# A change to a kernel

A Trainium2 kernel in raw Bass. Each change is traced through the code before it is run; then its result is given, and at the end why.

## The inputs

From the reference program:

~~~python
kernel_name = 'mk_xattn_ffn_d1_seqx_r8_7ddd89'
~~~

The reference program's inputs, by name, type and shape:

~~~text
x: float32 [64, 64, 256]
ctx_1024: float32 [64, 64, 128]
L0_xattn_Wq: float32 [256, 256]
L0_xattn_bq: float32 [256]
L0_xattn_Wk: float32 [128, 256]
L0_xattn_bk: float32 [256]
L0_xattn_Wv: float32 [128, 256]
L0_xattn_bv: float32 [256]
L0_xattn_Wkv_dca: float32 [128, 512]
L0_xattn_bkv_dca: float32 [512]
L0_xattn_qn_w: float32 [16]
L0_xattn_qn_b: float32 [16]
L0_xattn_kn_w: float32 [16]
L0_xattn_kn_b: float32 [16]
L0_xattn_kn_dca_w: float32 [16]
L0_xattn_kn_dca_b: float32 [16]
L0_xattn_Wo: float32 [256, 256]
L0_xattn_bo: float32 [256]
L0_ffn_router_weight: float32 [16, 256]
L0_ffn_e_bias: float32 [16]
L0_ffn_w_up: float32 [16, 256, 128]
L0_ffn_w_down: float32 [16, 128, 256]
L0_ffn_shared_up: float32 [256, 512]
L0_ffn_shared_down: float32 [512, 256]
~~~

## The kernel

This version passes the check below. Parts that the changes do not touch are left out, as marked.

~~~python
import math
from contextlib import ExitStack
import concourse.bass as bass
from concourse import mybir
F32 = mybir.dt.float32
I32 = mybir.dt.int32
ALU = mybir.AluOpType
ACT = mybir.ActivationFunctionType
AX = mybir.AxisListType
P = 128
NB, SQ, D = 64, 64, 256
SK, KD = 64, 128
DCA = 16
SM = SK - DCA
H = 16
HD = D // H
# ... lines 17 to 20 left out
NG, GSZ = 4, 4
# ... lines 22 to 36 stand in the diff
SLOTS = SLOT_TILES * P
KC = D // P
# ... lines 39 to 43 left out
GSTEPS = TT // (2 * GT)
# ... lines 45 to 51 stand in the diff
    def __init__(self, eng, sem, per_step, step):
        self.eng, self.sem, self.per, self.n = eng, sem, per_step, 0
# ... lines 54 to 64 left out
def xattn_moe(nc, x, ctx, Wq, bq, Wk, bk, Wv, bv, Wkvd, bkvd, qn_w, qn_b, kn_w, kn_b, kd_w, kd_b, Wo, bo,
              router, e_bias, w_up, w_down, sh_up, sh_down, out):
    stack = ExitStack()
    with stack:
        def sb(name, shape, dt=F32):
            return stack.enter_context(nc.sbuf_tensor(name, shape, dt))
        def sem(name):
            return stack.enter_context(nc.semaphore(name))
        ps = stack.enter_context(nc.psum_tensor("ps", [P, 8, 512], F32))
# ... lines 74 to 82 stand in the diff
        ident = sb("ident", [P, P])
        tri = sb("tri", [P, P])
        ones = sb("ones", [P, P])
# ... lines 86 to 91 stand in the diff
        wo_sb = sb("wo_sb", [P, KC, D])
# ... lines 93 to 97 left out
        router_sb = sb("router_sb", [P, KC, E])
# ... lines 99 to 106 stand in the diff
        ln_eps = sb("ln_eps", [P, 4, 2])
# ... lines 108 to 110 left out
        X2 = sb("X2", [P, PAIRS, D])
        XN2 = sb("XN2", [P, PAIRS, D])
        logits = sb("logits", [P, PAIRS, E])
        xT_ch = sb("xT_ch", [P, 2, KC, SCH])
        kdT = sb("kdT", [P, PAIRS, SETS, DCA])
# ... lines 116 to 125 left out
        packed = sb("packed", [1, 2 * HSTEPS])
# ... lines 127 to 134 stand in the diff
        etmp = routing_part(512, 512).rearrange("p (t e) -> p t e", e=E)
# ... lines 136 to 142 left out
        loop_stack = ExitStack()
# ... lines 144 to 155 stand in the diff
        var = sbl("var", [P, 72])
        root = sbl("root", [P, 72])
# ... lines 158 to 164 stand in the diff
        ctx_parts = sbl("ctx_parts", [P, 2, H, 2, HD])
# ... lines 166 to 172 stand in the diff
        mv = sbl("mv", [P, 4, 2])
        shift = sbl("shift", [P, 2])
        rst_d = sbl("rst_d", [P, 4, 2 * DT * H])
        bias_cols = sbl("bias_cols", [P, 4, P])
        y_d = X2[:, 0:DT, :].rearrange("p n (c d) -> p (n c) d", c=2)
        yT_d = X2[:, DT:2 * DT, :].rearrange("p n (c d) -> p (n c) d", c=2)
# ... lines 179 to 192 stand in the diff
        up_sb = sb("up_sb", [P, E, KC, MI])
# ... lines 194 to 212 left out
        s_zero = sem("slots_zeroed")
        s_const = sem("constants_ready")
        s_prep = sem("weights_prepared")
# ... lines 216 to 218 left out
        s_bcol = sem("bias_columns_ready")
# ... lines 220 to 226 stand in the diff
        s_xst = sem("first_layernorm_stats")
        s_var = sem("variances_gathered")
        s_hv = sem("head_variances")
# ... lines 230 to 236 left out
        s_yT_ps = sem("yT_in_psum")
# ... lines 238 to 244 left out
        s_vp = sem("v_ready")
# ... lines 246 to 251 left out
        s_qT_ps = sem("qT_in_psum")
# ... lines 253 to 262 stand in the diff
        s_rsum = sem("inverse_sums_ready")
        s_pT_ps = sem("probsT_in_psum")
        s_pT = sem("probsT_ready")
        s_pv_ps = sem("probs_v_in_psum")
        s_norm = sem("ctx_parts_ready")
# ... lines 268 to 272 left out
        s_xn2 = sem("xn2_ready")
        s_x2T_ps = sem("xn2T_in_psum")
# ... lines 275 to 281 stand in the diff
        d_yT = sem("dca_yT_ready")
        d_kv_ps = sem("dca_kv_in_psum")
        d_k = sem("dca_k_ready")
        d_v = sem("dca_v_ready")
# ... lines 286 to 288 left out
        d_seed = sem("dca_root_seeds")
# ... lines 290 to 296 stand in the diff
        s_r = sem("shared_relu_ready")
# ... lines 298 to 334 left out
        def root_error(dve, v, t):
            return dve.scalar_tensor_tensor(t, t, -0.5, v, ALU.mult, ALU.mult)
        def root_better(dve, r, t):
            return dve.scalar_tensor_tensor(r, t, 1.5, r, ALU.add, ALU.mult)
# ... lines 339 to 344 stand in the diff
            return not isinstance(g, int) or g >= n
# ... lines 346 to 358 left out
        dca_kv_bank = [bank[n] for n in (4, 0, 5, 1, 2, 6, 7, 3)]
# ... lines 360 to 364 left out
        def _(sp):
            sp.dma_start(wkvd_sb[:, :], Wkvd).then_inc(s_wd, 16)
            sp.dma_start(bkvd_sb[:, :], all_rows(bkvd)).then_inc(s_wd, 16)
            for u in range(8):
                sp.dma_start(y_d[u * DCA:(u + 1) * DCA, :, :],
                             ctx[8 * u:8 * u + 8, SM:SK, :].rearrange("n k d -> k n d")).then_inc(d_in, 16)
            def load_x(g):
                if g >= XBUF:
                    sp.wait_ge(s_xbo, g - XBUF + 1)
# ... lines 374 to 383 stand in the diff
                sp.dma_start(ln_in[i:i + 1, :].rearrange("a (r d) -> a r d", d=HD),
                             row1(v).unsqueeze(1).to_broadcast([1, P // HD, HD])).then_inc(s_wl, 16)
            for c, v in enumerate((bk, bv)):
                sp.dma_start(ln_in[6 + c:7 + c, :].rearrange("a (h d) -> a h d", d=HD),
                             row1(v).rearrange("a (h t d) -> a t h d", t=2, d=HD)[:, 1, :, :]).then_inc(s_wl, 16)
            sp.dma_start(ln_in[8:10, :], bkvd.rearrange("(t c p) -> t c p", t=2, c=KC)[1]).then_inc(s_wl, 16)
            sp.dma_start(router_in[:, :], router).then_inc(s_wl, 16)
            for k in range(KC):
# ... lines 392 to 457 stand in the diff
            def tiles(dram, n):
# ... lines 459 to 504 left out
        def _(pool):
# ... lines 506 to 511 left out
            pool.affine_select(out=tri[:, :], in_=zeros[:, 0:P], compare_op=ALU.is_gt, fill=-1.0, base=0,
                               pattern=[[1, P]], channel_multiplier=-1).then_inc(s_const, 1)
            pool.affine_select(out=eighth[:, :], in_=ones[:, 0:8], compare_op=ALU.is_ge, fill=0.0, base=0,
                               pattern=[[-16, 8]], channel_multiplier=1).then_inc(s_const, 1)
            pool.wait_ge(s_const, 6)
            pool.affine_select(out=eighth[:, :], in_=eighth[:, :], compare_op=ALU.is_ge, fill=0.0, base=15,
# ... lines 518 to 523 stand in the diff
            pool.memset(minus[:, :], -1.0).then_inc(s_const, 1)
            pool.memset(log_seed[:, :], math.log(SEED)).then_inc(s_const, 1)
# ... lines 526 to 538 stand in the diff
                pool.memset(digit[:, :, j:j + 1], float(E ** j)).then_inc(s_iota, 1)
            pool.iota(desc[:, :, :], pattern=[[-1, E]], base=E, channel_multiplier=0,
                      allow_small_or_imprecise_dtypes=True).then_inc(s_iota, 1)
            def add_bo(g):
# ... lines 543 to 549 stand in the diff
                v, r, t = var[:, 4:72], root[:, 4:72], root_t[:, :]
                n = N_RT * (b + 1)
                pool.wait_ge(s_seed, b + 2)
                pool.tensor_tensor(shift[:, :], var[:, 2:4], minus[:, :], ALU.mult).then_inc(s_nw, 1)
# ... lines 554 to 559 left out
                pool.tensor_tensor(r, r, t, ALU.mult).then_inc(s_nw, 1)
                pool.wait_ge(s_nw, n + 5)
                pool.tensor_tensor(shift[:, :], shift[:, :], root[:, 6:8], ALU.mult).then_inc(s_nw, 1)
# ... lines 563 to 571 stand in the diff
                    pool.wait_ge(s_qT_ps, g)
                pool.tensor_tensor(qn[:, :, :].rearrange("p u (h d) -> p (u h) d", d=HD),
                                   q_sb[:, :, :].rearrange("p u (h d) -> p (u h) d", d=HD),
                                   root[:, 40:72].unsqueeze(2).to_broadcast([P, 32, HD]), ALU.mult)\
                    .then_inc(s_qn, 1)
            def add_ctx(g, u):
# ... lines 578 to 580 left out
                pool.tensor_tensor(ctx_sb[:, u, :].rearrange("p (h d) -> p h d", d=HD), ctx_parts[:, u, :, 0, :],
                                   ctx_parts[:, u, :, 1, :], ALU.add).then_inc(s_ctx, 1)
# ... lines 583 to 593 stand in the diff
            def step(i):
# ... lines 595 to 603 left out
                if active(i - 2):
                    for u in range(2):
# ... lines 606 to 613 stand in the diff
                    for k in range(2):
                        pool.indirect_dma_start(slot_x[f][:, :],
                                                bass.IndirectOffsetOnAxis(ap=slot_i[:, k, t:t + 1], axis=0),
                                                XN2[:, t, :], None).then_inc(s_scat[f], 16)
# ... lines 618 to 642 left out
        def _(act):
            def evac(dst, src):
                return act.activation(dst, src, ACT.Copy)
            def copy_yT(g):
# ... lines 647 to 653 stand in the diff
                if g >= 1:
                    act.wait_ge(s_q_ps, g)
# ... lines 656 to 667 stand in the diff
                    act.wait_ge(s_hv, N_HV * (b + 1))
                act.activation(log_var[:, :], var[:, 4:72], ACT.Ln).then_inc(s_ln, 1)
# ... lines 670 to 674 left out
                act.activation(root[:, 4:72], log_var[:, :], ACT.Exp, bias=log_seed[:, 0:1], scale=-0.5)\
# ... lines 676 to 692 stand in the diff
                act.activation(sq[:, 1, :, 0:HD], q_sb[:, :, :].rearrange("p u (h d) -> p (u h) d", d=HD),
# ... lines 694 to 708 stand in the diff
                act.wait_ge(s_sub, 2 * g + (u + 1))
                act.activation(probs[:, u, :, :], probs[:, u, :, :], ACT.Exp, scale=SCALE).then_inc(s_exp, 1)
# ... lines 711 to 730 left out
            def copy_dca_kT():
                for t in range(DT):
                    act.wait_ge(d_kT_ps, t + 1)
                    act.activation(kdT[:, :, :, :].rearrange("p (u t) s k -> p t u s k", t=DT)[:, t, :, :, :],
                                   dca_bank[t].rearrange("p (s u k) -> p u s k", s=SETS, u=8), ACT.Identity,
                                   bias=ln_col[:, 5:6], scale=ln_col[:, 4:5]).then_inc(d_kT, 1)
# ... lines 737 to 776 left out
# ... lines 777 to 796 stand in the diff
                        .then_inc(d_sq, 1)
            act.wait_ge(s_prep_ps, 1)
            evac(ln_col[:, :], bank[2][:, 0:10]).then_inc(s_col, 1)
# ... lines 800 to 818 left out
            def shared_step(i):
                for j in range(2):
                    for m in range(NM):
# ... lines 822 to 827 left out
# ... lines 828 to 834 stand in the diff
# ... lines 835 to 873 left out
        def _(pe):
# ... lines 875 to 895 left out
            pe.wait_ge(d_v, 5)
            pe.transpose(bank[2][:, 0:10], ln_in[:, :], ident[0:10, 0:10])
            for k in range(KC):
                last = pe.transpose(bank[2][:, 16 + k * E:16 + (k + 1) * E], router_in[:, k * P:(k + 1) * P],
# ... lines 900 to 910 stand in the diff
# ... lines 911 to 917 left out
            def project_q(g):
# ... lines 919 to 921 left out
                for u in range(2):
                    for k in range(KC):
                        last = pe.matmul(bank[1][:, u * D:(u + 1) * D], xnT[:, u, k, :], wq_sb[:, k, :],
                                         start=(k == 0), stop=(k == KC - 1))
# ... lines 926 to 935 stand in the diff
                pe.wait_ge(s_k, g + 1)
# ... lines 937 to 952 stand in the diff
# ... lines 953 to 959 left out
            def scores(g, u):
# ... lines 961 to 964 left out
# ... lines 965 to 976 stand in the diff
# ... lines 977 to 987 left out
                for n in range(HP):
                    last = pe.transpose(probsT_ps[u][:, n // 4, (n % 4) * P:(n % 4 + 1) * P], flat[:, n * P:(n + 1) * P],
                                        ident[:, :])
# ... lines 991 to 1009 stand in the diff
# ... lines 1010 to 1025 left out
            def transpose_xn2(g):
                pe.wait_ge(s_xn2, g + 1)
                if active(g + 1):
                    pe.wait_ge(s_norm, 2 * g + 3)
# ... lines 1030 to 1036 stand in the diff
                if active(g + 5):
# ... lines 1038 to 1200 left out
        def _(dve):
# ... lines 1202 to 1231 left out
            def gather_vars(b):
# ... lines 1233 to 1238 left out
                dve.tensor_tensor(var[:, 0:8].rearrange("p (s t) -> p t s", s=2), mv[:, :, :], ln_eps[:, :, :],
# ... lines 1240 to 1246 stand in the diff
                dve.wait_ge(s_q_ps, g + 1)
# ... lines 1248 to 1254 left out
            def copy_k(g):
# ... lines 1256 to 1264 stand in the diff
            def score_max(g, u):
                dve.wait_ge(s_s_ps, 2 * g + (u + 1))
                for c, (lo, hi) in enumerate(parts):
                    dve.tensor_reduce(pmax[:, u, c, :], score_cols[:, :, lo:hi], AX.X, ALU.max).then_inc(s_max, 1)
# ... lines 1269 to 1276 left out
            def normalise_ctx(g, u):
# ... lines 1278 to 1291 stand in the diff
                rows = X2[:, 2 * g:2 * g + 2, :]
                dve.tensor_tensor(rows, bank[0].rearrange("p (u n) -> p u n", u=2), rows, ALU.add).then_inc(s_x2, 1)
            def step(i):
# ... lines 1295 to 1314 left out
                if active(i - 1):
# ... lines 1316 to 1322 stand in the diff
            dve.wait_ge(s_wq, 16 * 3)
# ... lines 1324 to 1340 left out
            for n in range(2):
                dve.wait_ge(d_sq, n + 1)
                cols = slice(n * DT * H, (n + 1) * DT * H)
                k = ch.done(dve.tensor_reduce(rst_d[:, 3, cols], sq_d[:, n * DT:(n + 1) * DT, :]
                                              .rearrange("p n (h d) -> p (n h) d", d=HD), AX.X, ALU.add))
# ... lines 1346 to 1353 stand in the diff
            v, r, t = rst_d[:, 0, :], rst_d[:, 1, :], rst_d[:, 3, :]
# ... lines 1355 to 1400 left out
            def place(f, ch):
# ... lines 1402 to 1409 left out
                src, dsts, step, cur = cnt, [tmp, third], 1, 0
                dve.wait_ge(s_cnt, f + 1)
                while step < TT:
                    dst = dsts[cur % 2]
                    ch.done(dve.tensor_copy(dst[:, 0:step, :], src[:, 0:step, :]))
                    link(dve.tensor_tensor(dst[:, step:, :], src[:, step:, :], src[:, 0:TT - step, :], ALU.add))
                    src, step, cur = dst, 2 * step, cur + 1
# ... lines 1417 to 1557 left out
~~~

## The check

Each version is built for the chip and then run in the instruction-level simulator with its race detector on. The run must end, and the outputs must be finite and agree with the reference within bounds. A version can fail by a data race, a semaphore race, a deadlock, NaN or inf, wrong values, a read of memory that it has not written, or a refusal by the build. The simulator fills memory that was never written with NaN and refuses most reads of bytes that still belong to an earlier tile.

## Change 1, to the kernel above

~~~diff
--- before.py
+++ after.py
@@ -22,15 +22,16 @@
 PAIRS = NB // 2
 GROUPS = PAIRS // 2
 SETS = H // 4
-MR = 2 * SM
 CW = 4 * SK
-PVW = 2 * (2 * HD + 2)
-VROW = H // 2 * PVW
+HW = 2 * HD + 2
+VBUF = 3
+VROWS = 4 * (H // 2) * HW
+N_VZ = 8
 N_HV, N_RT = 2, 6
 HP = H // 2
 TT = PAIRS // 2
 SLOT_TILES = 48
-N_CONST = 15
+N_CONST = 16
 DT = PAIRS // 8
 UNROLL = 4
 GT = 2
@@ -45,7 +46,7 @@
 COMBINE = HSTEPS + 1
 SH_FIRST = NCH // 4
 BIG = 1e30
-XBUF = 3
+XBUF = 4
 SEED = 0.5 ** (1 / 3)
 NEWTON = 1.5 / SEED
 class Chain:
@@ -74,9 +75,7 @@
         bank = [ps[:, n, :] for n in range(8)]
         score_ps = ps[:, 2:4, :].rearrange("p r n -> p (r n)")
         probsT_ps = [ps[:, 4:6, :], ps[:, 0:2, :]]
-        pv_ps = [ps[:, 6:8, 0:4 * PVW], ps[:, 0:2, 0:4 * PVW]]
-        v_dram = nc.dram_tensor("v_dram", [GROUPS, 2, SK, 2, 2, VROW], F32, kind="Internal").ap()
-        v_dca_rows = v_dram.rearrange("(v w) q r b u n -> w b u q v r n", w=2)
+        pv_ps = [ps[:, 6:8, 0:HP * HW], ps[:, 0:2, 0:HP * HW]]
         xn2T_dram = nc.dram_tensor("xn2T_dram", [KC, P, NB * SQ], F32, kind="Internal").ap()
         slot_x = [nc.dram_tensor(f"slot_x{f}", [SLOTS, D], F32, kind="Internal").ap() for f in range(2)]
         slot_y = [nc.dram_tensor(f"slot_y{f}", [SLOTS, D], F32, kind="Internal").ap() for f in range(2)]
@@ -86,6 +85,7 @@
         zeros = sb("zeros", [P, D])
         eighth = sb("eighth", [P, 8])
         quad = sb("quad", [P, 4])
+        half = sb("half", [P, 2])
         wq_sb = sb("wq_sb", [P, KC, D])
         wkv_sb = sb("wkv_sb", [P, 2 * D])
         wkvd_sb = sb("wkvd_sb", [P, 2 * D])
@@ -99,8 +99,8 @@
         ebias_sb = sb("ebias_sb", [P, E])
         ln_in = sb("ln_in", [10, P])
         ln_col = sb("ln_col", [P, 10])
-        k_w4 = sb("k_w4", [P, 4])
-        k_b4 = sb("k_b4", [P, 4])
+        k_w2 = sb("k_w2", [P, 2])
+        k_b2 = sb("k_b2", [P, 2])
         su_sb = sb("su_sb", [P, KC, SI])
         sd_sb = sb("sd_sb", [P, SI // P, D])
         wmean = sb("wmean", [P, 7, H])
@@ -127,8 +127,10 @@
         packed_i = sb("packed_i", [1, HSTEPS, 2], I32)
         experts_i = sb("experts_i", [1, STEPS], I32)
         desc = sb("desc", [P, 1, E])
-        v_aug = sb("v_aug", [P, 2, 2, 2, VROW])
-        routing = v_aug[:, :, :, :, :].rearrange("p a b u n -> p (a b u n)")
+        v_rows = sb("v_rows", [P, 3968])
+        routing = v_rows[:, :]
+        v_aug = v_rows[:, 0:VBUF * VROWS].rearrange("p (v u b n e) -> p v u b n e", v=VBUF, u=2, b=2, e=HW)
+        v_cols = v_rows[:, 0:VBUF * VROWS].rearrange("p (m e) -> p m e", e=HW)
         def routing_part(first, n):
             return routing[:, first:first + n]
         sel = routing_part(0, 512).rearrange("p (t e) -> p t e", e=E)
@@ -144,12 +146,12 @@
         def sbl(name, shape, dt=F32):
             return loop_stack.enter_context(nc.sbuf_tensor(name, shape, dt))
         x_in = sbl("x_in", [P, XBUF, 2, D])
-        y_in = sbl("y_in", [P, 2, KD])
+        y_in = sbl("y_in", [P, 2, 2, KD])
         xnT = sbl("xnT", [P, 2, KC, P])
-        yT = sbl("yT", [P, 2, P])
+        yT = sbl("yT", [P, 2, 2, SK])
         q_sb = sbl("q_sb", [P, 2, D])
         k_sb = sbl("k_sb", [P, 2, D])
-        v_pad = sbl("v_pad", [P, 2 * (2 * VROW + PVW // 2)])
+        v_d = sbl("v_d", [P, 2 * DT, D])
         sq = sbl("sq", [P, 2, 2 * H, HD + 1])
         qn = sbl("qn", [P, 2, D])
         kn = sbl("kn", [P, 2 * D])
@@ -158,7 +160,7 @@
         root_t = sbl("root_t", [P, 68])
         log_var = sbl("log_var", [P, 68])
         qT = sbl("qT", [P, 2, KC, P])
-        k_bd = sbl("k_bd", [P, 2, SETS, 4, SK])
+        k_bd = sbl("k_bd", [P, 2, 2, SETS, 2, SK])
         probs = sbl("probs", [P, 2, H, SK])
         pmax = sbl("pmax", [P, 2, 2, H])
         prec = sbl("prec", [P, 2, H, 2])
@@ -166,7 +168,6 @@
         ctx_sb = sbl("ctx_sb", [P, 2, D])
         probsT = sbl("probsT", [P, 2, 2, 512])
         ctxT = sbl("ctxT", [P, 2, KC, P])
-        xn2 = sbl("xn2", [P, 2, D])
         xn2T = sbl("xn2T", [P, KC, 2, P])
         bn = sbl("bn", [P, 2, 6])
         bn2 = sbl("bn2", [P, 2, 6])
@@ -179,14 +180,8 @@
         k_d = XN2[:, 0:2 * DT, :]
         sq_d = XN2[:, 2 * DT:4 * DT, :]
         kn_d = XN2[:, 4 * DT:6 * DT, :].rearrange("p (t b) d -> p t b d", b=2)
-        v_stage = [routing.rearrange("p (q n e) -> p q n e", q=2, n=DT),
-                   X2[:, 2 * DT:2 * DT + 4 * VROW // 128, :].rearrange("p n d -> p (n d)")[:, 0:2 * DT * VROW]
-                   .rearrange("p (q n e) -> p q n e", q=2, n=DT)]
         wkv_heads = wkv_sb[:, :].rearrange("p (h t d) -> p t h d", t=2, d=HD)
         key_bias = bkv_sb[:, :].rearrange("p (h t d) -> p t h d", t=2, d=HD)[:, 0, :, :]
-        v_pad_rows = v_pad[:, 0:4 * VROW].rearrange("p (q n) -> p q n", q=2)
-        v_pad_heads = v_pad[:, :].rearrange("p (q n) -> p q n", q=2)[:, :, 0:2 * VROW]\
-            .rearrange("p q (h e) -> p q h e", e=PVW)
         loop_stack.close()
         relu = sb("relu", [P, 2, SCH])
         hid = sb("hid", [P, 2, SI // P, SCH])
@@ -220,7 +215,7 @@
         s_bo_ps = sem("bias_through_wo_in_psum")
         s_bo = sem("output_bias_ready")
         s_x = [sem(f"x_loaded{n}") for n in range(XBUF)]
-        s_y_in = sem("context_loaded")
+        s_y_in = [sem(f"context_loaded{n}") for n in range(2)]
         s_ch = sem("setup_chain")
         s_centred = sem("weights_centred")
         s_bn = sem("first_layernorm_sums")
@@ -253,10 +248,8 @@
         s_kbd = sem("k_main_blocks_ready")
         s_kbdd = sem("k_dca_blocks_ready")
         s_qT = sem("qT_ready")
-        s_vz = sem("v_padding_zeroed")
-        s_v1 = sem("v_padding_ready")
-        s_vst = sem("v_rows_stored")
-        s_v = [sem(f"v_rows_placed{n}") for n in range(2)]
+        s_vz = sem("v_buffers_prepared")
+        s_v = [sem(f"dca_v_placed{n}") for n in range(VBUF)]
         s_s_ps = sem("scores_in_psum")
         s_sub = sem("scores_minus_max")
         s_exp = sem("exp_ready")
@@ -275,7 +268,6 @@
         s_x2T = sem("xn2T_ready")
         s_l_ps = sem("logits_in_psum")
         s_l = sem("logits_stored")
-        s_stx = sem("xn2_stored")
         s_stT = sem("xn2T_stored")
         d_in = sem("dca_rows_loaded")
         d_yT_ps = sem("dca_yT_in_psum")
@@ -290,7 +282,6 @@
         d_kn = sem("dca_kn_ready")
         d_kT_ps = sem("dca_kT_in_psum")
         d_kT = sem("dca_kT_stored")
-        d_vst = sem("dca_v_stored")
         s_iota = sem("tile_numbers_ready")
         s_xTc = [sem(f"xT_chunk_loaded{j}") for j in range(2)]
         s_u_ps = sem("shared_up_in_psum")
@@ -339,6 +330,9 @@
         def wait_alone(eng, sem_, value):
             eng.wait_ge(sem_, value)
             eng.sem_inc(s_alone, 1)
+        def pair_at(n):
+            bank_, c, rr = n // 4, n // 2 % 2, n % 2
+            return 4 * c + 2 * rr + bank_
         def active(g):
             return 0 <= g < GROUPS
         def since(g, n):
@@ -374,10 +368,10 @@
                 sp.dma_start(x_in[:, g % XBUF, :, :], x_rows[256 * g:256 * g + 256, :].rearrange("(u p) d -> p u d", p=P))\
                     .then_inc(s_x[g % XBUF], 16)
             def load_y(g):
-                if g >= 1:
-                    sp.wait_ge(s_yT_ps, g)
-                sp.dma_start(y_in[:, :, :], ctx[4 * g:4 * g + 4, :, :].rearrange("(u b) k d -> (b k) u d", b=2))\
-                    .then_inc(s_y_in, 16)
+                if g >= 2:
+                    sp.wait_ge(s_yT_ps, g - 1)
+                sp.dma_start(y_in[:, g % 2, :, :], ctx[4 * g:4 * g + 4, :, :].rearrange("(u b) k d -> (b k) u d", b=2))\
+                    .then_inc(s_y_in[g % 2], 16)
             load_x(0)
             load_y(0)
             for i, v in enumerate((qn_w, qn_b, kn_w, kn_b, kd_w, kd_b)):
@@ -392,66 +386,49 @@
                 sp.dma_start(wo_sb[:, k, :], Wo[k * P:(k + 1) * P, :]).then_inc(s_wo, 16)
             sp.dma_start(bo_sb[:, :], all_rows(bo)).then_inc(s_wo, 16)
             sp.dma_start(ebias_sb[:, :], all_rows(e_bias)).then_inc(s_wo, 16)
-            def store_dca():
-                for n in range(2 * DT):
-                    t, b = n // 2, n % 2
-                    sp.wait_ge(d_v, n + 1)
-                    for q in range(2):
-                        sp.dma_start(v_dca_rows[t // 2, b, t % 2, q, :, SM:SK, :], v_stage[n // DT][:, q, n % DT, :])\
-                            .then_inc(d_vst, 16)
-            def store_v(g):
-                sp.wait_ge(s_vp, g + 1)
+            def place_dca(g):
+                if g == 0:
+                    sp.wait_ge(s_vz, N_VZ)
+                if g < 2:
+                    sp.wait_ge(d_v, 2 * DT)
+                if g >= VBUF:
+                    sp.wait_ge(s_pv_ps, 2 * (g - VBUF) + 2)
+                u8, w = g // 2, g % 2
+                src = v_d[DCA * u8:DCA * u8 + DCA, DT * w:DT * w + DT, :].rearrange("k n (h q d) -> k (n h) q d", q=2, d=HD)
+                dst = v_cols[:, HP * 4 * (g % VBUF):HP * 4 * (g % VBUF + 1), HD:2 * HD]
                 for q in range(2):
-                    sp.dma_start(v_dram[g, q, 0:SM, :, :, :].rearrange("k b u n -> b k (u n)"), v_pad_rows[0:MR, q, :])\
-                        .then_inc(s_vst, 16)
-            def place_v(g):
-                if g == 0:
-                    sp.wait_ge(d_vst, 16 * 4 * DT)
-                sp.wait_ge(s_vst, 32 * (g + 1))
-                if g >= 2:
-                    sp.wait_ge(s_pv_ps, 2 * g - 2)
-                sp.dma_start(v_aug[:, g % 2, :, :, :], v_dram[g, :, :, :, :, :].rearrange("q r b u n -> (q r) b u n"))\
-                    .then_inc(s_v[g % 2], 16)
-            def store_xn2(g):
-                sp.wait_ge(s_xn2, g + 1)
-                sp.dma_start(XN2[:, 2 * g:2 * g + 2, :], xn2[:, :, :]).then_inc(s_stx, 16)
+                    sp.dma_start(dst[SK * q + SM:SK * q + SK, :, :], src[:, :, q, :]).then_inc(s_v[g % VBUF], 16)
             def store_xn2T(g):
                 sp.wait_ge(s_x2T, g + 1)
                 sp.dma_start(xn2T_dram[:, :, 256 * g:256 * g + 256].rearrange("k p n -> p k n"),
                              xn2T[:, :, :, :].rearrange("p k u n -> p k (u n)")).then_inc(s_stT, 16)
-            def zero_slots(n):
-                rows = SLOTS // 4
-                sp.dma_start(slot_x[n // 4][rows * (n % 4):rows * (n % 4 + 1), :].rearrange("(t p) d -> p t d", p=P),
-                             zeros[:, :].unsqueeze(1).to_broadcast([P, rows // P, D])).then_inc(s_zero, 16)
+            def zero_slots(g):
+                rows = SLOTS // GROUPS
+                for f in range(2):
+                    sp.dma_start(slot_x[f][rows * g:rows * g + rows, :].rearrange("(t p) d -> p t d", p=P),
+                                 zeros[:, :].unsqueeze(1).to_broadcast([P, rows // P, D])).then_inc(s_zero, 16)
             def step(i):
-                if active(i):
-                    load_x(i)
-                    load_y(i)
+                if active(i + 1):
+                    load_x(i + 1)
+                    load_y(i + 1)
+                if active(i - 1):
+                    place_dca(i - 1)
+                if active(i - 5):
+                    store_xn2T(i - 5)
                 if active(i - 3):
-                    place_v(i - 3)
-                if active(i - 5):
-                    store_xn2(i - 5)
-                    store_xn2T(i - 5)
-                if active(i - 2):
-                    store_v(i - 2)
-                if 8 <= i < 16:
-                    zero_slots(i - 8)
+                    zero_slots(i - 3)
             def load_chunks(i):
                 for j in range(2):
                     sp.dma_start(xT_ch[:, j, :, :],
                                  xn2T_dram[:, :, bass.ds(SCH * 2 * i + SCH * j, SCH)].rearrange("k p n -> p k n"))\
                         .then_inc(s_xTc[j], 16)
-            load_x(1)
             sp.wait_ge(s_const, N_CONST)
-            load_y(1)
-            store_dca()
-            for i in range(2, GROUPS + 4):
+            for i in range(GROUPS + 4):
                 step(i)
             sp.wait_ge(s_stT, 16 * 4)
             load_chunks(0)
             step(GROUPS + 4)
             sp.wait_ge(s_stT, 16 * GROUPS)
-            sp.wait_ge(s_stx, 16 * GROUPS)
             for i in range(1, SH_FIRST + 1):
                 sp.wait_ge(s_u_ps, 2 * NM * i)
                 load_chunks(i)
@@ -518,6 +495,8 @@
                                pattern=[[16, 8]], channel_multiplier=-1).then_inc(s_const, 1)
             pool.wait_ge(s_const, 7)
             pool.tensor_tensor(quad[:, :], eighth[:, 0:4], eighth[:, 4:8], ALU.add).then_inc(s_const, 1)
+            pool.wait_ge(s_const, 8)
+            pool.tensor_tensor(half[:, :], quad[:, 0:2], quad[:, 2:4], ALU.add).then_inc(s_const, 1)
             pool.memset(sq[:, :, :, HD], EPS_HEAD).then_inc(s_const, 1)
             pool.memset(ln_eps[:, :, 0], 0.0).then_inc(s_const, 1)
             pool.memset(ln_eps[:, :, 1], EPS_LN).then_inc(s_const, 1)
@@ -526,13 +505,17 @@
             pool.memset(newton[:, :], NEWTON).then_inc(s_const, 1)
             pool.memset(var[:, :], 1.0).then_inc(s_const, 1)
             pool.memset(mv[:, :, :], 1.0).then_inc(s_const, 1)
-            pool.memset(v_pad[:, :], 0.0).then_inc(s_vz, 1)
-            pool.wait_ge(s_vz, 3)
+            pool.memset(yT[:, :, :, SM:SK], 0.0).then_inc(s_vz, 1)
+            pool.wait_ge(s_vz, 2)
             for q in range(2):
-                for st in v_stage:
-                    pool.memset(st[:, q, :, :].rearrange("p n (h e) -> p n h e", e=PVW)
-                                [:, :, :, q * (PVW // 2) + 2 * HD + 1], 1.0).then_inc(s_v1, 1)
-            pool.memset(v_pad_heads[:, :, :, 2 * HD], 1.0).then_inc(s_v1, 1)
+                pool.memset(v_cols[SK * q:SK * q + SM, :, 2 * HD], 1.0).then_inc(s_vz, 1)
+            pool.wait_ge(s_vz, 4)
+            for q in range(2):
+                pool.memset(v_cols[SK * q + 32:SK * q + SK, :, 2 * HD + 1], 1.0).then_inc(s_vz, 1)
+            pool.wait_ge(s_vz, 6)
+            for q in range(2):
+                pool.memset(v_cols[SK * q + 32:SK * q + SM, :, 2 * HD + 1], 0.0).then_inc(s_vz, 1)
+            pool.wait_ge(s_vz, N_VZ)
             pool.iota(tile_no[:, :, :], pattern=[[1, SLOT_TILES]], base=0, channel_multiplier=0,
                       allow_small_or_imprecise_dtypes=True).then_inc(s_iota, 1)
             for j in range(UNROLL):
@@ -543,7 +526,7 @@
                 pool.wait_ge(s_x[g % XBUF], 16 * (g // XBUF + 1))
                 if g == 0:
                     pool.wait_ge(s_bo, 1)
-                    pool.wait_ge(d_vst, 16 * 4 * DT)
+                    pool.wait_ge(d_kv_ps, 2 * DT)
                 pool.tensor_tensor(X2[:, 2 * g:2 * g + 2, :], x_in[:, g % XBUF, :, :],
                                    bo_sb[:, :].unsqueeze(1).to_broadcast([P, 2, D]), ALU.add).then_inc(s_xbo, 1)
             def newton_roots(b):
@@ -563,9 +546,9 @@
             def normalise_k(g):
                 if g >= 1:
                     pool.wait_ge(s_kT_ps, g)
-                pool.tensor_tensor(kn[0:MR, :].rearrange("p (n d) -> p n d", d=HD),
-                                   k_sb[0:MR, :, :].rearrange("p b (h d) -> p (b h) d", d=HD),
-                                   root[0:MR, 8:40].unsqueeze(2).to_broadcast([MR, 32, HD]), ALU.mult)\
+                pool.tensor_tensor(kn[:, :].rearrange("p (n d) -> p n d", d=HD),
+                                   k_sb[:, :, :].rearrange("p b (h d) -> p (b h) d", d=HD),
+                                   root[:, 8:40].unsqueeze(2).to_broadcast([P, 32, HD]), ALU.mult)\
                     .then_inc(s_kn, 1)
             def normalise_q(g):
                 if g >= 1:
@@ -583,11 +566,11 @@
             def dca_blocks(g):
                 if g == 0:
                     pool.wait_ge(d_kT, DT)
-                else:
-                    pool.wait_ge(s_s_ps, 2 * g)
-                for j in range(4):
-                    last = pool.tensor_tensor(k_bd[:, :, :, j, SM:SK], kdT[:, 2 * g:2 * g + 2, :, :],
-                                              quad[:, j:j + 1].unsqueeze(1).unsqueeze(1)
+                if g >= 2:
+                    pool.wait_ge(s_s_ps, 2 * g - 2)
+                for j in range(2):
+                    last = pool.tensor_tensor(k_bd[:, g % 2, :, :, j, SM:SK], kdT[:, 2 * g:2 * g + 2, :, :],
+                                              half[:, j:j + 1].unsqueeze(1).unsqueeze(1)
                                               .to_broadcast([P, 2, SETS, DCA]), ALU.mult)
                 last.then_inc(s_kbdd, 1)
             pool.wait_ge(s_const, N_CONST + 1)
@@ -606,8 +589,8 @@
                         add_ctx(i - 2, u)
             for i in range(-1, GROUPS + 3):
                 step(i)
-            pool.wait_ge(s_zero, 16 * 8)
-            pool.wait_ge(s_stx, 16 * GROUPS)
+            pool.wait_ge(s_zero, 16 * 2 * GROUPS)
+            pool.wait_ge(s_xn2, GROUPS)
             for f in range(2):
                 pool.wait_ge(s_slot, f + 1)
                 for t in range(TT * f, TT * f + TT):
@@ -647,7 +630,7 @@
                 act.wait_ge(s_yT_ps, g + 1)
                 if g >= 1:
                     act.wait_ge(s_v_ps, g)
-                evac(yT[:, :, 0:MR].rearrange("p u (b k) -> p u b k", b=2),
+                evac(yT[:, :, :, 0:SM],
                      bank[0][:, 0:2 * P].rearrange("p (u b k) -> p u b k", u=2, b=2)[:, :, :, 0:SM]).then_inc(s_yT, 1)
             def copy_xT(g):
                 act.wait_ge(s_xT_ps, g + 1)
@@ -656,12 +639,12 @@
                 evac(xnT[:, :, :, :], bank[4].rearrange("p (u k n) -> p u k n", u=2, k=KC)).then_inc(s_xT, 1)
             def copy_v(g):
                 act.wait_ge(s_v_ps, g + 1)
-                if g >= 1:
-                    act.wait_ge(s_vst, 32 * g)
-                else:
-                    act.wait_ge(s_v1, 5)
-                evac(v_pad_heads[0:MR, :, :, 0:HD], bank[5][0:MR, :].rearrange("p (h q d) -> p q h d", q=2, d=HD))\
-                    .then_inc(s_vp, 1)
+                if g == 0:
+                    act.wait_ge(s_vz, N_VZ)
+                if g >= VBUF:
+                    act.wait_ge(s_pv_ps, 2 * (g - VBUF) + 2)
+                evac(v_cols[:, HP * 4 * (g % VBUF):HP * 4 * (g % VBUF + 1), 0:HD],
+                     bank[5].rearrange("p (m d) -> p m d", d=HD)).then_inc(s_vp, 1)
             def root_seeds(b):
                 act.wait_ge(s_var, b + 2)
                 if active(b):
@@ -676,17 +659,14 @@
                     .then_inc(s_seed, 1)
             def normalise_x2(g):
                 act.wait_ge(s_nw, N_RT * (g + 5))
-                if g >= 1:
-                    act.wait_ge(s_x2T_ps, g)
-                    act.wait_ge(s_stx, 16 * g)
                 for u in range(2):
-                    row = X2[:, 2 * g + u:2 * g + u + 1, :].rearrange("p a n -> p (a n)")
-                    last = act.activation(xn2[:, u, :], row, ACT.Identity, bias=shift[:, u:u + 1],
+                    row, dst = (x_[:, 2 * g + u:2 * g + u + 1, :].rearrange("p a n -> p (a n)") for x_ in (X2, XN2))
+                    last = act.activation(dst, row, ACT.Identity, bias=shift[:, u:u + 1],
                                           scale=root[:, 6 + u:7 + u])
                 last.then_inc(s_xn2, 1)
             def square_k(g):
                 act.wait_ge(s_k, g + 1)
-                act.activation(sq[0:MR, 0, :, 0:HD], k_sb[0:MR, :, :].rearrange("p b (h d) -> p (b h) d", d=HD),
+                act.activation(sq[:, 0, :, 0:HD], k_sb[:, :, :].rearrange("p b (h d) -> p (b h) d", d=HD),
                                ACT.Square, scale=0.25).then_inc(s_sqk, 1)
             def square_q(g):
                 act.wait_ge(s_q, g + 1)
@@ -694,15 +674,17 @@
                                ACT.Square, scale=0.25).then_inc(s_sqq, 1)
             def main_blocks(g):
                 act.wait_ge(s_kT_ps, g + 1)
-                if g >= 1:
-                    act.wait_ge(s_s_ps, 2 * g)
-                src = bank[6][:, 0:SETS * MR].rearrange("p (s k) -> p s k", k=SM)
-                for j in range(4):
-                    dst = k_bd[:, :, :, j, 0:SM].rearrange("p u s k -> p (u s) k")
-                    last = act.activation(dst, src, ACT.Identity, bias=k_b4[:, j:j + 1], scale=k_w4[:, j:j + 1])
+                if g >= 2:
+                    act.wait_ge(s_s_ps, 2 * g - 2)
+                src = bank[6].rearrange("p (s k) -> p s k", k=SK)[:, :, 0:SM]
+                for j in range(2):
+                    dst = k_bd[:, g % 2, :, :, j, 0:SM].rearrange("p u s k -> p (u s) k")
+                    last = act.activation(dst, src, ACT.Identity, bias=k_b2[:, j:j + 1], scale=k_w2[:, j:j + 1])
                 last.then_inc(s_kbd, 1)
             def copy_qT(g):
                 act.wait_ge(s_qT_ps, g + 1)
+                if g >= 1:
+                    act.wait_ge(s_s_ps, 2 * g)
                 act.activation(qT[:, :, :, :], bank[7].rearrange("p (u c n) -> p u c n", u=2, c=KC), ACT.Identity,
                                bias=ln_col[:, 1:2], scale=ln_col[:, 0:1]).then_inc(s_qT, 1)
             def exponent(g, u):
@@ -777,20 +759,12 @@
             act.dma_start(wkv_sb[:, D:], Wv).then_inc(s_wk, 16)
             act.dma_start(bkv_sb[:, 0:D], all_rows(bk)).then_inc(s_wk, 16)
             act.dma_start(bkv_sb[:, D:], all_rows(bv)).then_inc(s_wk, 16)
-            act.wait_ge(s_const, 2)
-            evac(v_stage[1].rearrange("p q n e -> p (q n e)").rearrange("p (r d) -> p r d", d=D),
-                 zeros[:, :].unsqueeze(1).to_broadcast([P, 4 * VROW // P, D])).then_inc(s_vz, 1)
             for n in range(2):
                 act.wait_ge(d_yT_ps, n + 1)
                 evac(yT_d[:, DT * n:DT * n + DT, :], bank[6 + n].rearrange("p (n k) -> p n k", n=DT)).then_inc(d_yT, 1)
-            act.wait_ge(s_v1, 4)
             for n in range(2 * DT):
                 act.wait_ge(d_k, n + 1)
-                for q in range(2):
-                    last = evac(v_stage[n // DT][:, q, n % DT, :].rearrange("p (h e) -> p h e", e=PVW)
-                                [:, :, q * (PVW // 2) + HD:q * (PVW // 2) + 2 * HD],
-                                dca_kv_bank[n][:, D:].rearrange("p (h q d) -> p q h d", q=2, d=HD)[:, q, :, :])
-                last.then_inc(d_v, 1)
+                evac(v_d[:, n, :], dca_kv_bank[n][:, D:]).then_inc(d_v, 1)
                 if n % DT == DT - 1:
                     m = n // DT
                     act.activation(sq_d[:, DT * m:DT * m + DT, :], k_d[:, DT * m:DT * m + DT, :], ACT.Square)\
@@ -828,7 +802,6 @@
                         act.activation(hid[:, j, m, :], relu[:, n % 2, :], ACT.Square).then_inc(s_hid, 1)
             shared_step(0)
             act.wait_ge(s_stT, 16 * GROUPS)
-            act.wait_ge(s_stx, 16 * GROUPS)
             act.dma_start(up_sb[:, :, :, :], w_up.rearrange("e (k p) i -> p e k i", p=P)).then_inc(s_w2, 16)
             act.dma_start(down_sb[:, :, :], w_down.rearrange("e i d -> i e d")).then_inc(s_w2, 16)
             for i in range(1, SH_FIRST):
@@ -900,11 +873,11 @@
                                     ident[0:E, 0:E])
             last.then_inc(s_prep_ps, 1)
             def transpose_y(g):
-                pe.wait_ge(s_y_in, 16 * g + 16)
+                pe.wait_ge(s_y_in[g % 2], 16 * (g // 2 + 1))
                 if g >= 3:
                     pe.wait_ge(s_pT, 2 * g - 4)
                 for u in range(2):
-                    last = pe.transpose(bank[0][:, u * P:(u + 1) * P], y_in[:, u, :], ident[:, :])
+                    last = pe.transpose(bank[0][:, u * P:(u + 1) * P], y_in[:, g % 2, u, :], ident[:, :])
                 last.then_inc(s_yT_ps, 1)
             def transpose_x(g):
                 pe.wait_ge(s_x[g % XBUF], 16 * (g // XBUF + 1))
@@ -926,10 +899,12 @@
                 last.then_inc(s_q_ps, 1)
             def project_k(g):
                 pe.wait_ge(s_yT, g + 1)
+                if g == 0:
+                    pe.wait_ge(s_vz, N_VZ)
                 if g >= 1:
                     pe.wait_ge(s_vp, g)
                 for u in range(2):
-                    last = pe.matmul(bank[5][0:MR, u * D:(u + 1) * D], yT[:, u, 0:MR], wkv_heads[:, 0, :, :],
+                    last = pe.matmul(bank[5][:, u * D:(u + 1) * D], yT[:, u, :, :].rearrange("p b k -> p (b k)"), wkv_heads[:, 0, :, :],
                                      start=True, stop=True)
                 last.then_inc(s_k_ps, 1)
             def project_v(g):
@@ -937,16 +912,17 @@
                 if g >= 2:
                     pe.wait_ge(s_pT, 2 * g - 3)
                 for u in range(2):
-                    last = pe.matmul(bank[5][0:MR, u * D:(u + 1) * D], yT[:, u, 0:MR], wkv_heads[:, 1, :, :],
-                                     start=True, stop=True)
+                    for b in range(2):
+                        for q in range(2):
+                            last = pe.matmul(bank[5][SK * q:SK * q + SK, (2 * u + b) * P:(2 * u + b + 1) * P],
+                                             yT[:, u, b, :], wkv_heads[:, 1, q:H:2, :], start=True, stop=True)
                 last.then_inc(s_v_ps, 1)
             def transpose_k(g):
                 pe.wait_ge(s_kn, g + 1)
                 if g >= 2:
                     pe.wait_ge(s_norm, 2 * g - 3)
                 for s in range(SETS):
-                    last = pe.transpose(bank[6][:, s * MR:(s + 1) * MR], kn[0:MR, s * P:(s + 1) * P],
-                                        ident[0:MR, 0:MR])
+                    last = pe.transpose(bank[6][:, s * P:(s + 1) * P], kn[:, s * P:(s + 1) * P], ident[:, :])
                 last.then_inc(s_kT_ps, 1)
             def transpose_q(g):
                 pe.wait_ge(s_qn, g + 1)
@@ -965,12 +941,13 @@
                 if g or u:
                     pe.wait_ge(s_sub, 2 * g + u)
                 for c in range(KC):
-                    for r in range(2):
+                    for r in range(4):
                         for b in range(2):
-                            last = pe.matmul(score_ps[64 * b:64 * b + 64, r * 512 + c * CW:r * 512 + (c + 1) * CW],
-                                             qT[64 * r:64 * r + 64, u, c, 64 * b:64 * b + 64],
-                                             k_bd[64 * r:64 * r + 64, u, 2 * c + b, :, :].rearrange("p j k -> p (j k)"),
-                                             start=True, stop=True)
+                            col = (r % 2) * 512 + c * CW + (r // 2) * P
+                            last = pe.matmul(score_ps[64 * b:64 * b + 64, col:col + P],
+                                             qT[32 * r:32 * r + 32, u, c, 64 * b:64 * b + 64],
+                                             k_bd[32 * r:32 * r + 32, g % 2, u, 2 * c + b, :, :]
+                                             .rearrange("p j k -> p (j k)"), start=True, stop=True)
                 last.then_inc(s_s_ps, 1)
             def transpose_probs(g, u):
                 pe.wait_ge(s_exp, 2 * g + (u + 1))
@@ -991,19 +968,18 @@
                 last.then_inc(s_pT_ps, 1)
             def probs_v(g, u):
                 if u == 0:
-                    pe.wait_ge(s_v[g % 2], 16 * (g // 2 + 1))
+                    pe.wait_ge(s_v[g % VBUF], 32 * (g // VBUF + 1))
                 elif active(g + 3):
                     pe.wait_ge(s_yT, g + 4)
                 pe.wait_ge(s_pT, 2 * g + (u + 1))
-                for r in range(2):
-                    for c in range(KC):
-                        for j in range(2):
-                            n, hp = 2 * c + j, 2 * r + j
-                            for b in range(2):
-                                last = pe.matmul(pv_ps[u][64 * b:64 * b + 64, c, hp * PVW:(hp + 1) * PVW],
-                                                 probsT[:, u, r, n * P + 64 * b:n * P + 64 * b + 64],
-                                                 v_aug[:, g % 2, b, u, (4 * c + hp) * PVW:(4 * c + hp + 1) * PVW],
-                                                 start=True, stop=True)
+                for n in range(HP):
+                    m = pair_at(n)
+                    for q in range(2):
+                        rows = slice(SK * q, SK * q + SK)
+                        for b in range(2):
+                            last = pe.matmul(pv_ps[u][64 * b:64 * b + 64, q, m * HW:(m + 1) * HW],
+                                             probsT[rows, u, n // 4, n % 4 * P + 64 * b:n % 4 * P + 64 * b + 64],
+                                             v_aug[rows, g % VBUF, u, b, m, :], start=True, stop=True)
                 last.then_inc(s_pv_ps, 1)
             def transpose_ctx(g):
                 pe.wait_ge(s_ctx, 2 * g + 2)
@@ -1030,7 +1006,7 @@
                 for u in range(2):
                     for k in range(KC):
                         last = pe.transpose(bank[7][:, (u * KC + k) * P:(u * KC + k + 1) * P],
-                                            xn2[:, u, k * P:(k + 1) * P], ident[:, :])
+                                            XN2[:, 2 * g + u, k * P:(k + 1) * P], ident[:, :])
                 last.then_inc(s_x2T_ps, 1)
             def route(g):
                 pe.wait_ge(s_x2T, g + 1)
@@ -1240,7 +1216,7 @@
                                   ALU.add).then_inc(s_var, 1)
             def head_vars(g):
                 dve.wait_ge(s_sqk, g + 1)
-                dve.tensor_reduce(var[0:MR, 8:40], sq[0:MR, 0, :, :], AX.X, ALU.add).then_inc(s_hv, 1)
+                dve.tensor_reduce(var[:, 8:40], sq[:, 0, :, :], AX.X, ALU.add).then_inc(s_hv, 1)
                 dve.wait_ge(s_sqq, g + 1)
                 dve.tensor_reduce(var[:, 40:72], sq[:, 1, :, :], AX.X, ALU.add).then_inc(s_hv, 1)
             def copy_q(g):
@@ -1256,9 +1232,9 @@
                 dve.wait_ge(s_k_ps, g + 1)
                 if g >= 1:
                     dve.wait_ge(s_kn, g)
-                dve.tensor_tensor(k_sb[0:MR, :, :].rearrange("p b (h d) -> p b h d", d=HD),
-                                  bank[5][0:MR, :].rearrange("p (b h d) -> p b h d", b=2, d=HD),
-                                  key_bias[0:MR, :, :].unsqueeze(1).to_broadcast([MR, 2, H, HD]), ALU.add)\
+                dve.tensor_tensor(k_sb[:, :, :].rearrange("p b (h d) -> p b h d", d=HD),
+                                  bank[5][:, :].rearrange("p (b h d) -> p b h d", b=2, d=HD),
+                                  key_bias[:, :, :].unsqueeze(1).to_broadcast([P, 2, H, HD]), ALU.add)\
                     .then_inc(s_k, 1)
             parts = ((0, SM), (SM, SK))
             score_cols = score_ps[:, :].rearrange("p (h k) -> p h k", k=SK)
@@ -1278,14 +1254,13 @@
                 dve.wait_ge(s_pv_ps, 2 * g + (u + 1))
                 if g >= 1:
                     dve.wait_ge(s_ctx, 2 * g + (u - 1))
-                blocks = pv_ps[u].rearrange("p c (h e) -> p c h e", e=PVW // 2)
-                dve.reciprocal(prec[:, u, :, :].rearrange("p (c h) t -> p c h t", c=KC), blocks[:, :, :, 2 * HD:])\
-                    .then_inc(s_rsum, 1)
+                blocks = pv_ps[u].rearrange("p q (n e) -> p q n e", e=HW)
+                inverse = prec[:, u, :, :].rearrange("p (q n) t -> p q n t", q=2)
+                dve.reciprocal(inverse, blocks[:, :, :, 2 * HD:]).then_inc(s_rsum, 1)
                 dve.wait_ge(s_rsum, 2 * g + (u + 1))
-                dve.tensor_tensor(ctx_parts[:, u, :, :, :].rearrange("p (c h) t d -> p c h t d", c=KC),
-                                  blocks[:, :, :, 0:2 * HD].rearrange("p c h (t d) -> p c h t d", t=2),
-                                  prec[:, u, :, :].rearrange("p (c h) t -> p c h t", c=KC).unsqueeze(4)
-                                  .to_broadcast([P, KC, HP, 2, HD]), ALU.mult).then_inc(s_norm, 1)
+                dve.tensor_tensor(ctx_parts[:, u, :, :, :].rearrange("p (n q) t d -> p q n t d", q=2),
+                                  blocks[:, :, :, 0:2 * HD].rearrange("p q n (t d) -> p q n t d", t=2),
+                                  inverse.unsqueeze(4).to_broadcast([P, 2, HP, 2, HD]), ALU.mult).then_inc(s_norm, 1)
             def residual(g):
                 dve.wait_ge(s_xbo, g + 1)
                 dve.wait_ge(s_o_ps, g + 1)
@@ -1316,7 +1291,7 @@
                     copy_q(i - 1)
                 if active(i - 4):
                     residual(i - 4)
-            dve.memset(v_stage[0], 0.0).then_inc(s_vz, 1)
+            dve.memset(v_rows[:, 0:VBUF * VROWS], 0.0).then_inc(s_vz, 1)
             dve.wait_ge(s_wd, 16 * 2)
             ch.need(centre(0, [heads_of(wkvd_sb[:, 0:D]), heads_of(bkvd_sb[:, 0:D])]))
             dve.sem_inc(s_centred, 1)
@@ -1346,8 +1321,8 @@
             ch.need(k)
             dve.tensor_scalar(rst_d[:, 0, :], rst_d[:, 3, :], 1.0 / HD, EPS_HEAD, ALU.mult, ALU.add).then_inc(d_var, 1)
             dve.wait_ge(s_col, 2)
-            dve.tensor_scalar(k_w4[:, :], quad[:, :], ln_col[:, 2:3], None, ALU.mult)
-            dve.tensor_scalar(k_b4[:, :], quad[:, :], ln_col[:, 3:4], None, ALU.mult).then_inc(s_prep, 1)
+            dve.tensor_scalar(k_w2[:, :], half[:, :], ln_col[:, 2:3], None, ALU.mult)
+            dve.tensor_scalar(k_b2[:, :], half[:, :], ln_col[:, 3:4], None, ALU.mult).then_inc(s_prep, 1)
             dve.wait_ge(s_bo_ps, 1)
             dve.tensor_tensor(bo_sb[:, :], bank[6][:, 0:D], bo_sb[:, :], ALU.add).then_inc(s_bo, 1)
             dve.wait_ge(d_seed, 1)
~~~

### Trace

1. The hunks in order, without judgement.
 - Constants: `HW = 34`, `VBUF = 3`, `VROWS = 4*8*34 = 1088`, `N_VZ = 8`, `N_CONST = 16`, `XBUF = 4`.
 - `v_dram` goes; `pv_ps` is two banks of 272 columns. `half`, `k_w2`, `k_b2` are new. `v_rows` [P, 3968] carries `v_aug` and `v_cols`.
 - `y_in` doubles, `yT` is padded to 64 keys, `v_pad`, `v_stage` and `xn2` go, `v_d` arrives, and `k_bd` has two buffers.
 - `s_y_in` becomes two semaphores and `s_v` three; `s_v1`, `s_vst`, `s_stx`, `d_vst` go.
 - SP: `place_dca` replaces the DRAM round trip, `zero_slots` is spread over 16 groups, and loads run one step ahead.
 - Pool: `half`, pad and indicator memsets, two-way DCA blocks.
 - ACT: `copy_v` into `v_cols`, `normalise_x2` into `XN2`, two-way `main_blocks`, a new wait in `copy_qT`.
 - PE: padded k and v, 32-row scores, 64-row `probs_v`. DVE: full-row operands and a new `normalise_ctx` layout.

2. Constants. Is `N_CONST = 16` the right count? The second `eighth` select is increment 7, `quad` 8, `half` 9, then `sq` 10, `ln_eps` 11 and 12, `minus` 13, `log_seed` 14, `newton` 15, `var` 16, `mv` 17. The unchanged wait for `N_CONST + 1` is therefore 17. `pool.wait_ge(s_const, 8)` stands between `quad` and `half`, so the write of `quad` cannot be missed. `half[p, j]` is 1 where `p // 16 % 2 == j`, as a 32-row block needs.

3. Value buffers. 3 * 1088 = 3264 columns fit in 3968. `s_vz` receives one from the DVE memset and one from the `yT` pad, then 2, 2 and 2, with waits 2, 4, 6, 8 between. Column 32 is 1 on rows 0–47 and 64–111. Column 33 is 1 on 32–63 and 96–127, then 0 on 32–47 and 96–111. Starts are 0, 32, 64, 96. `project_k(0)`, `copy_v(0)` and `place_dca(0)` wait for `N_VZ`.

4. DCA values. `v_d` index n = 4w + 2u + b, the removed store having used `t // 2`, `t % 2`, `b`. `src` takes rows `16*u8` and n from `4*w`; group 0 reads u8 = 0, w = 0; group 15 reads rows 112–127, n 4–7. (n h) gives 32 blocks in (u, b, pair) order, the order of `v_aug`. Each group adds 32 to `s_v[g % 3]`; group 3 reaches 64 and `probs_v` waits `32 * (g // 3 + 1)` = 64. Group 3 rewrites buffer 0 after `s_pv_ps` 2, both halves of group 0. Group 15 waits for 26, group 12.

5. Does `probs_v` see `copy_v`? The old chain through `s_vst` is gone. `project_k(g+1)` waits `s_vp` for g + 1 and, by the `s_yT` wait of `probs_v`, is placed around three groups ahead. For g = 15 no later `project_k` exists. Then the path is `s_exp`, an ACT increment; ScalarE is a strict FIFO according to the Trainium skill's PSUM page, but ACT's step order is left out. The producing `copy_v(15)` would naturally precede `exponent(15, u)`; the residue is small.

6. Head order. `pair_at(n)`: scores put row block r of half c at bank `r % 2`, offset `c*256 + (r // 2)*128`, so n = 4(r % 2) + 2c + r // 2 and m = 4c + r. For n = 5: bank_ 1, c 0, rr 1, m = 3, and r = 3 indeed lands there. Head is 2m + q; `wkv_heads[:, 1, q:H:2, :]` and `(h q d)` give the same. `normalise_ctx` writes `(n q)`, restoring natural order.

7. Keys. Bank 6 column is `s*128 + b*64 + k` with s = 2u + c, so `(s k)` walks (u, c, b), matching `2*c + b` in scores. The pad columns 48–63 are skipped and filled by `dca_blocks`. Buffer `g % 2` waits for `s_s_ps` 2g - 2, the two scores of g - 2. The dropped 2g wait protected `qT`; `copy_qT` now carries `act.wait_ge(s_s_ps, 2 * g)`.

8. Row tiles and banks. `probs_v` sends row half q to its own bank. In `scores`, r = 0 and r = 2 (partitions 0–31 and 64–95) both write bank 2 on one column half, with only r = 1 matmuls between. The Trainium skill's PSUM page says different row tiles may not access one bank at the same time, so silicon is exposed here. In the program the four matmuls are on one queue and write disjoint columns, each with `start=True, stop=True`, so no value depends on their order. Whether the simulator's detector treats such a same-queue pair as a conflict is not shown. This stays open. The start at partition 96 is a legal row tile position by the TensorE page.

9. DRAM and X2 reuse. `add_bo(0)` swaps `d_vst` for `d_kv_ps` 8: `yT_d` in `X2` is then read for the last time, and `v_stage[1]` no longer lives there. `XN2` written by ACT overlays `k_d`, `sq_d`, `kn_d`; these are consumed upstream of `d_kT`, hence of the first scores. Pool's scatter waits `s_xn2` 16, ACT's own completion.

10. Loads. `load_y(2)` waits `s_yT_ps` 1, the transpose of group 0; `transpose_y(2)` waits 32 on `s_y_in[0]`. `load_x(4)` waits `s_xbo` 1. SP step 20 stores `xn2T` of group 15. `zero_slots` runs 16 times, 384 rows = 3 tiles, 32 DMAs in all, and Pool waits `16 * 2 * GROUPS`.

11. Can SP or ACT block in a ring? SP step i needs x and y slots freed by groups i - 3 and i - 1, then pv of i - 4, then `xn2T` of i - 5. Group i's value placement comes at step i + 1, before its `probs_v`. ACT's `copy_v(g)` needs pv of g - 3, whose `s_pT` 2g - 4 precedes the 2g - 3 that `project_v(g)` itself awaits. No ring appears in the printed lines.

12. Removed ACT wait `s_v1, 4` also implied that Pool had finished `quad` and `log_seed`. DVE now reads `half` after `s_col`; whether DVE, PE or ACT waits on `s_const` earlier is in omitted lines, and this cannot be settled.

13. Shapes and space. The `normalise_ctx` product keeps 5-axis views, t and d merging in output and PSUM input. Space falls: `v_pad` 2244, `xn2` 512 and 384 columns of `v_aug` go; `v_d` 2048, `x_in` 512 and `y_in` 256 arrive.

14. Weighing. Counts, layouts and buffer reuse close. The riskiest new access is the 32-row `scores` write, with two row tiles in one bank; its data are safe through disjoint columns and `start=True, stop=True`, but no printed line separates the tiles in time. If the version fails, that bank conflict or the `half` read would be met as a race. With neither shown to be flagged, a pass is slightly the likelier forecast.

Verdict before the run: it passes the check (chance of passing: 59 in 100).

### Result

The version failed with a data race.

~~~text
PsumBankConflict: PSUM bank conflict (core 0): PE WRITE(ps) and the earlier PE WRITE(ps) both use PSUM bank 2, partitions 0-31, and nothing orders them: the earlier instruction is PE instruction #82 and engine PE is only synchronized with PE instructions through #81. PSUM collision: two Tensor Engine matmuls from different row tiles (stationary operands at SBUF partitions 0 and 64, tiling mode 32x64) write the same PSUM bank quadrant (partitions 0-63 and 0-63) without ordering. The PE array runs different row tiles of one tiling mode concurrently; on trn2 this is NRT error 1004 (PSUM_COLLISION) at 4 or more fp32 columns per matmul and silently wrong sums at 1-2 columns.
Prior Instruction I-2821 :  PE Matmult wait:S[k_dca_blocks_ready]>=1 out=[dt.float32@ps_set+1024:[[4096, 64], [1, 128]]] in=[dt.float32@k_bd_set:[[2048, 32], [1, 128]], dt.float32@qT_set:[[512, 32], [1, 64]]] start_tensor_calc=True stop_tensor_calc=True tile_size=(32, 64) tile_position=(0, 0) 
Current Instruction I-2825 :  PE Matmult out=[dt.float32@ps_set+1152:[[4096, 64], [1, 128]]] in=[dt.float32@k_bd_set+131072:[[2048, 32], [1, 128]], dt.float32@qT_set+32768:[[512, 32], [1, 64]]] start_tensor_calc=True stop_tensor_calc=True tile_size=(32, 64) tile_position=(64, 0) 
~~~

## Trying a fix

Step 8 found this fault. I-2821 is r = 0 (position 0) and I-2825 is r = 2 (position 64), four matmuls later; both write bank 2, partitions 0-63, in `scores`. The pair r = 1 and r = 3 shares bank 3 alike. A completion wait must separate them.

~~~diff
--- before.py
+++ after.py
@@ -252,4 +252,5 @@
         s_v = [sem(f"dca_v_placed{n}") for n in range(VBUF)]
         s_s_ps = sem("scores_in_psum")
+        s_s_half = sem("first_score_rows_in_psum")
         s_sub = sem("scores_minus_max")
         s_exp = sem("exp_ready")
@@ -941,12 +942,16 @@
                 if g or u:
                     pe.wait_ge(s_sub, 2 * g + u)
-                for c in range(KC):
-                    for r in range(4):
-                        for b in range(2):
-                            col = (r % 2) * 512 + c * CW + (r // 2) * P
-                            last = pe.matmul(score_ps[64 * b:64 * b + 64, col:col + P],
-                                             qT[32 * r:32 * r + 32, u, c, 64 * b:64 * b + 64],
-                                             k_bd[32 * r:32 * r + 32, g % 2, u, 2 * c + b, :, :]
-                                             .rearrange("p j k -> p (j k)"), start=True, stop=True)
+                for rr in range(2):
+                    if rr == 1:
+                        last.then_inc(s_s_half, 1)
+                        pe.wait_ge(s_s_half, 2 * g + (u + 1))
+                    for c in range(KC):
+                        for r in (2 * rr, 2 * rr + 1):
+                            for b in range(2):
+                                col = (r % 2) * 512 + c * CW + rr * P
+                                last = pe.matmul(score_ps[64 * b:64 * b + 64, col:col + P],
+                                                 qT[32 * r:32 * r + 32, u, c, 64 * b:64 * b + 64],
+                                                 k_bd[32 * r:32 * r + 32, g % 2, u, 2 * c + b, :, :]
+                                                 .rearrange("p j k -> p (j k)"), start=True, stop=True)
                 last.then_inc(s_s_ps, 1)
             def transpose_probs(g, u):
~~~

Each call now finishes r = 0 and 1 before r = 2 and 3 start, so a bank never has two row tiles in flight; the existing `s_sub` wait separates calls. The count is one per call, 2g + u + 1, raised and awaited on PE, so no ring arises. One semaphore is added while several went. `probs_v` already gives each row half its own bank. The remaining risk is a later fault, from `probs_v` onward, that this one hid. Chance of passing: 77 in 100.

The patched version passed the check.

The pass confirms the diagnosis and clears the simulator's detector; the patched version was not run on a chip. The patch cures the fault: `pe.wait_ge(s_s_half, 2 * g + (u + 1))` follows completion of rows 0-63, so rows 64-127 start later. It gives up the overlap of `r = 0`, `1` with `r = 2`, `3`. The 32-row blocks stay. No other printed place needs the same mend.

## Why change 1 failed

The rule is in the message and in the Trainium skill's PSUM page: different row tiles may not write one bank × quadrant at the same time, and disjoint columns do not help. Before the change, `for r in range(2)` with columns from `r * 512` gave each 64-row tile its own bank. A chip would likely return error 1004, measured there at 4 or more fp32 columns per matmul; these write 128.

The trace in hindsight. Step 8 went wrong at its close. It found the pair and the bank, then argued "the four matmuls are on one queue and write disjoint columns, each with `start=True, stop=True`, so no value depends on their order". Only the detector's view was left open. The PSUM page states that the hardware does not arbitrate, and that such writes raise the error or give wrong sums. The matmuls in between are no wait.

Step 14 repeats the false comfort ("its data are safe") and weighs a stated hazard as an unknown of the detector. Tabulating row start, bank and partitions over `r` and `b` would have shown row starts 0 and 64 on bank 2, and 32 and 96 on bank 3, before the run.

Step 12's other suspicion, the read of `half`, is settled for the check: the patched version keeps that read, adds no wait for it, and passes. Which wait orders it is not shown in the printed lines.

To carry over. When a change splits a matmul's contraction into smaller row tiles, list stationary start partition against PSUM bank and output quadrant for every matmul. Two row tiles of one tiling mode on one bank × quadrant need a wait or an explicit drain between them, or separate banks, whatever the columns or the queue order.
